# A change to a kernel

A Trainium2 kernel in raw Bass for eight cores. Each change is traced through the code before it is run; then its result is given, and at the end why.

## The inputs

From the reference program:

~~~python
kernel_name = 'mk_vit_tower_d1_tok_img4096_r4_a9e5e8'
~~~

The reference program's inputs, by name, type and shape, before any split over the cores:

~~~text
x: float32 [32, 64, 64, 2]
L0_tok_A_abslog: float32 [64, 64]
L0_tok_A_phase: float32 [64, 64]
L0_attn_Wq: float32 [1024, 4096]
L0_attn_Wk: float32 [1024, 1024]
L0_attn_Wv: float32 [1024, 1024]
L0_attn_Wo: float32 [4096, 1024]
L0_ffn_gate_w: float32 [8, 1024]
L0_ffn_base_w: float32 [1024, 1024]
L0_ffn_base_b: float32 [1024]
L0_ffn_lora_A: float32 [8, 16, 1024]
L0_ffn_lora_B: float32 [8, 1024, 16]
~~~

## The kernel

This version passes the check below. Parts that the changes do not touch are left out, as marked.

~~~python
from contextlib import ExitStack
import numpy as np
import concourse.bass as bass
from concourse import mybir
F32 = mybir.dt.float32
F16 = mybir.dt.float16
BF16 = mybir.dt.bfloat16
ALU = mybir.AluOpType
ACT = mybir.ActivationFunctionType
X = mybir.AxisListType.X
CORES = 8
P = 128
BATCH, POS, NST = 32, 64, 64
SEQS = BATCH // CORES
HID = 1024
HALF = HID // 2
TOK = SEQS * POS
TILES = TOK // P
KC = HID // P
HEADS, KVH, DH = 32, 8, 128
GRP = HEADS // KVH
H2 = GRP // 2
QW, KVW = GRP * DH, 2 * DH
GW = QW + KVW
# ... lines 25 to 33 left out
COARSE = 16
FINE = HID // COARSE
HH = P // NST
HJ = POS // HH
CHUNK = 8
CHUNKS = HJ // CHUNK
MC = COARSE + 1
MAGIC = 12582912.0
PI = float(np.pi)
PAIRS = KC // 2
AUX = ["ag"] + [("base", c) for c in range(KC)] + ["lb"]
AUX_PER_GROUP = 2
PIECES = []
for g in range(KVH):
    own = [("w", g, i) for i in range(PAIRS)]
# ... lines 49 to 55 stand in the diff
WO_RING = 6
WO_LAG = 4
WO_EARLY = 3
def wo_slot(m):
    return m % WO_EARLY if m < 3 * WO_EARLY else m % (2 * WO_EARLY)
def wo_before(m):
    return max((x for x in range(m) if wo_slot(x) == wo_slot(m)), default=None)
WO_AHEAD = 4
WO_TAIL = {(-1, "t"): [(0, 0, 0)], (0, "kvB"): [(0, 0, 1)], (0, "t"): [(0, 1, 0), (0, 1, 1)], (0, "s"): [(0, 2, 0), (0, 2, 1)],
           (0, "v"): [(0, 3, 0)], (1, "qa"): [(0, 3, 1)], (1, "pt"): [(1, 0, 0), (1, 0, 1)]}
WO_ORDER = []
for x in range(WO_AHEAD, WO_N + WO_LAG):
    WO_ORDER += ([(1, x - WO_LAG)] if x > WO_AHEAD else []) + ([(0, x)] if x < WO_N else [])
def constants():
# ... lines 70 to 77 left out
    mult = [FINE * a for a in range(COARSE)] + [1] + list(range(FINE))
    return {
# ... lines 80 to 83 left out
        "mult": np.broadcast_to(np.array(mult, np.float32), (P, len(mult))).copy(),
        "before": np.broadcast_to((np.arange(NE)[None, :] < np.arange(NE)[:, None]).astype(np.float32).reshape(1, NE * NE), (P, NE * NE)).copy(),
# ... lines 86 to 88 left out
class Region:
    def __init__(self, tensor, words):
        self.tensor, self.words, self.used = tensor, words, 0
    def take(self, *shape, dt=F32):
        n = int(np.prod(shape))
        w = n if dt == F32 else n // 2
        assert self.used + w <= self.words, (self.used, w, self.words)
        flat = self.tensor[:, self.used:self.used + w]
        self.used += w
        if dt != F32:
            flat = flat.bitcast(dt)
        names = "abcde"[:len(shape)]
        return flat.rearrange(f"p ({' '.join(names)}) -> p {' '.join(names)}", **dict(zip(names, shape)))
def positive(eng, sem, value):
    if value > 0:
        eng.wait_ge(sem, value)
# ... lines 105 to 132 stand in the diff
    outer = lambda ri, q: cf[:, ri, chunk(q)].unsqueeze(3).broadcast_to([P, CHUNK, SEQS, COARSE])
    inner = lambda tab, q: tab[:, chunk(q)].unsqueeze(2).broadcast_to([P, CHUNK, SEQS, COARSE])
    def multipliers(act):
        act.dma_start(mult, io["mult"]).then_inc(mult_in, 16)
    def sync(sp):
        sp.dma_start(params.rearrange("p a j -> p (a j)"), io["params"]).then_inc(params_in, 16)
        sp.dma_start(cs.rearrange("p r j c -> p (r j c)"), io["x"]).then_inc(c_in, 16)
# ... lines 140 to 261 stand in the diff
        frb, fib = (t.unsqueeze(2).broadcast_to([P, HJ, SEQS]) for t in (fr, fi))
        for out, x, y in ((0, frb, fib), (1, fib, frb)):
# ... lines 264 to 283 stand in the diff
        ("rows_done", "stats", "var_ready", "sd_ready", "rs_ready", "shift_ready", "x_t", "x_hi", "x_lo"))
    xn_ready = [sem(f"n_xn_ready{t}") for t in range(TILES)]
    kept_rows = [sem(f"kept{t}") for t in range(TILES)]
    m.x_split = x_lo
    TURNS = COARSE // 4
    B = Region(m.base, m.base_words)
    B.used = B.words - TILES * HID
    xn = B.take(TILES, HID)
    st, mv, sd, rs, shift = (m.sb(n, shape) for n, shape in
        (("n_st", [P, TILES, COARSE // TURNS, 6]), ("n_mv", [P, TILES, 2]), ("n_sd", [P, TILES, 1]), ("n_rs", [P, TILES, 1]), ("n_shift", [P, 1])))
    carry = m.sb("n_carry", [P, TILES])
    R = [m.bank[4 + i] for i in range(4)]
    pX = [[m.bank[2 * t + j][:].rearrange("p (c n) -> p c n", c=4) for j in range(2)] for t in range(TILES)]
    half = lambda j: slice(j * HALF, (j + 1) * HALF)
    def rows(pe):
        for hh in range(HH):
            pe.wait_ge(m.h_copied[hh], CHUNKS)
        for a in range(COARSE):
            last = nc.tensor.transpose(R[a // TURNS][:, (a % TURNS) * P:(a % TURNS + 1) * P], m.hT[:, a, :], m.ident[:])
            if a % TURNS == TURNS - 1:
                last.then_inc(rows_done, 1)
    def kept(t, i):
        n = TURNS * FINE
        return (m.ht[:, t, i * n:(i + 1) * n].rearrange("p (a b) -> p a b", a=TURNS),
                R[i][:].rearrange("p (a x b) -> p x a b", a=TURNS, x=HH)[:, t])
    def keep(act, t, i):
        act.wait_ge(rows_done, i + 1)
        dst, src = kept(t, i)
        nc.scalar.activation(dst, src, ACT.Copy).then_inc(kept_rows[t], 1)
    def moments(dve, t, i):
        n = TURNS * FINE
        dve.wait_ge(kept_rows[t], i + 1)
        nc.vector.bn_stats(st[:, t, i, :], m.ht[:, t, i * n:(i + 1) * n]).then_inc(stats, 1)
    def variances(dve):
        v = nc.vector
        dve.wait_ge(stats, TILES * COARSE // TURNS)
# ... lines 320 to 323 left out
    def root(act):
        act.wait_ge(var_ready, 1)
        nc.scalar.activation(sd[:], mv[:, :, 1:2], ACT.Sqrt, bias=m.eps[:]).then_inc(sd_ready, 1)
    def normalise(dve):
        v = nc.vector
        dve.wait_ge(sd_ready, 1)
        v.reciprocal(rs[:], sd[:]).then_inc(rs_ready, 1)
# ... lines 331 to 333 left out
        for j in range(2):
            v.tensor_scalar(xn[:, 0, half(j)], m.ht[:, 0, half(j)], mv[:, 0, 0:1], rs[:, 0, :], ALU.subtract, ALU.mult).then_inc(xn_ready[0], 1)
    def normalise_act(act):
        act.wait_ge(shift_ready, 1)
        for j in range(2):
            nc.scalar.activation(xn[:, 1, half(j)], m.ht[:, 1, half(j)], ACT.Identity, bias=shift[:], scale=rs[:, 1, :]).then_inc(xn_ready[1], 1)
# ... lines 340 to 346 left out
    def columns(x, t, j):
        return x[:, 4 * j:4 * j + 4, :].rearrange("p k (c x j) -> p x k c j", c=SEQS, x=HH)[:, t]
    def features(t, j):
        return pX[t][j].rearrange("p k (c j) -> p k c j", c=SEQS)
    def high(act, j):
        for t in range(TILES):
            act.wait_ge(x_t, TILES * j + t + 1)
            nc.scalar.activation(columns(m.xh, t, j), features(t, j), ACT.Copy).then_inc(x_hi, 1)
    def low(dve, j):
        for t in range(TILES):
            dve.wait_ge(x_hi, TILES * j + t + 1)
            nc.vector.tensor_tensor(columns(m.xl, t, j), features(t, j), columns(m.xh, t, j), ALU.subtract).then_inc(x_lo, 1)
    return dict(rows=rows, keep=keep, moments=moments, variances=variances, root=root,
                normalise=normalise, normalise_act=normalise_act, transposes=transposes,
                high=high, low=low)
def weights_stage(nc, io, m):
    sem = m.sem
    w_in = [sem(f"w_in{i}") for i in range(STAGE)]
    w_high, w_pool, w_vec = sem("w_high"), sem("w_pool"), sem("w_vec")
    ring = Region(m.stage, STAGE * SLOT).take(STAGE, SLOT)
    def parts(k):
        piece = PIECES[k]
        if piece[0] == "w":
            _, g, i = piece
            dst = [m.Wg[g % 2][x][:, 2 * i:2 * i + 2, :].rearrange("p k n -> p (k n)") for x in range(2)]
            src = io["wqkv"][g, :, 2 * i * GW:(2 * i + 2) * GW]
        elif piece[0] == "base":
            c = piece[1]
            dst, src = [m.BT[x][:, c, :] for x in range(2)], io["base"][c]
        elif piece == "ag":
            dst, src = [m.AG[x].rearrange("p k n -> p (k n)") for x in range(2)], io["ag"]
        else:
            dst, src = m.LB, io["lb"]
        return ring[:, k % STAGE, 0:src.shape[-1]], dst, src
    def split(eng, count):
        positive(eng, w_pool, sum(POOLED[:max(count, 0)]))
        positive(eng, w_vec, count - sum(POOLED[:max(count, 0)]))
    def load(eng, k):
        staged, _, src = parts(k)
        split(eng, k - STAGE + 1)
        eng.dma_start(staged, src).then_inc(w_in[k % STAGE], 16)
    def high(act, k):
        staged, dst, _ = parts(k)
        act.wait_ge(w_in[k % STAGE], 16 * (k // STAGE + 1))
        if PIECES[k][0] == "w":
            positive(act, m.q_done, (PIECES[k][1] - 1) * TILES)
        nc.scalar.activation(dst[0], staged, ACT.Copy).then_inc(w_high, 1)
    def low_pool(pool, k):
        staged, dst, _ = parts(k)
        pool.wait_ge(w_high, k + 1)
        nc.gpsimd.tensor_tensor(dst[1], staged, dst[0], ALU.subtract).then_inc(w_pool, 1)
    def low(dve, k):
        staged, dst, _ = parts(k)
        dve.wait_ge(w_high, k + 1)
        nc.vector.tensor_tensor(dst[1], staged, dst[0], ALU.subtract).then_inc(w_vec, 1)
    m.weights_split = split
    return dict(load=load, high=high, low=low, low_pool=low_pool)
def wo_weights_stage(nc, io, m):
    sem = m.sem
    wo_in = [sem(f"wo_in{i}") for i in range(2 * WO_EARLY)]
    wo_high, wo_low = sem("wo_high"), sem("wo_low")
    m.wo_used = sem("wo_used")
    N = 2 * HID
    D = Region(m.work, m.work_words)
    m.late = D.take(WO_EARLY, N)
    m.late_words = D.used
    early = Region(m.stage, STAGE * SLOT).take(WO_EARLY, N)
# ... lines 414 to 416 left out
    m.WoS = [[halves[i // per].take(N, dt=dt) for dt in PARTS] for i in range(WO_RING)]
    def low_done(eng, x):
        eng.wait_ge(wo_low, x + 1)
    def load(eng, x):
        slot, before = wo_slot(x), wo_before(x)
        if before is not None:
            low_done(eng, before)
        elif slot < WO_EARLY:
            m.weights_split(eng, len(PIECES))
        else:
            eng.wait_ge(m.o_copied, STEPS)
        turn = sum(wo_slot(y) == slot for y in range(x))
        eng.dma_start(slots[slot].rearrange("p (i n) -> p i n", i=2), io["wo"][x]).then_inc(wo_in[slot], 16)
    def high(act, x):
# ... lines 431 to 436 left out
        nc.scalar.activation(m.WoS[x % WO_RING][0], slots[slot], ACT.Copy).then_inc(wo_high, 1)
    def low(dve, x):
        slot, part = wo_slot(x), m.WoS[x % WO_RING]
        dve.wait_ge(wo_high, x + 1)
        nc.vector.tensor_tensor(part[1], slots[slot], part[0], ALU.subtract).then_inc(wo_low, 1)
    return dict(load=load, high=high, low=low, low_done=low_done)
def attention_stage(nc, io, m):
    sem, bank = m.sem, m.bank
    ident, rope, masks, cum, xh, xl = m.ident, m.rope, m.masks, m.cum, m.xh, m.xl
    W = Region(m.work, m.work_words)
    KV = W.take(2, TILES, KVW)
    K, V = KV[:, :, :, 0:DH], KV[:, :, :, DH:KVW]
    kx, gate, Ek, eGn = (W.take(TILES, DH) for _ in range(4))
    eG, KR, KD = (W.take(2, TILES, DH) for _ in range(3))
    kt1, kt2 = (W.take(TILES, 2, DH // 2) for _ in range(2))
    qnb, qsum, qrs = (W.take(2, GRP) for _ in range(3))
    knb, ksum, krs = (W.take(TILES) for _ in range(3))
    snb, ssum, srs = (W.take(2, 4) for _ in range(3))
    E, QR, QD = (W.take(2, GRP, DH) for _ in range(3))
    t1, t2 = (W.take(GRP, 2, DH // 2) for _ in range(2))
    QT, ET = W.take(2, 2, GRP, POS, dt=F16), W.take(2, GRP, POS)
    KRT, KDT = W.take(2, P, dt=F16), W.take(P)
    Es, PR = (W.take(2, 4, POS) for _ in range(2))
    PT = W.take(2, H2 * P)
    QP, KVP = bank[0:2], bank[2][:].rearrange("p (t d) -> p t d", t=TILES)
    TQ, TE = (bank[i][:].rearrange("p (h d) -> p h d", h=GRP) for i in (3, 4))
    KG = bank[5][:].rearrange("p (i d) -> p i d", i=4)
    G, KRP, KDP = KG[:, 0:TILES, :], KG[:, TILES, :], KG[:, TILES + 1, :]
    SC = bank[6][:, 0:4 * POS].rearrange("p (j t) -> p j t", j=4)
    LT = bank[6][:, 4 * POS:].rearrange("p (h t) -> p h t", h=GRP)
    OP = [bank[i][:, 0:GRP * POS].rearrange("p (h t) -> p h t", h=GRP) for i in (7, 4)]
    own = lambda b: slice(b * POS, (b + 1) * POS)
    kv_done, kv_copied, q_done = sem("kv_done"), sem("kv_copied"), sem("q_done")
    qmax_ready, q_read, qexp_done, q_roped, qrs_ready, q_decayed = (sem(n) for n in
        ("qmax_ready", "q_read", "qexp_done", "q_roped", "qrs_ready", "q_decayed"))
    kmax_ready, kexp_done, k_terms, k_roped, krs_ready, k_decayed = (sem(n) for n in
        ("kmax_ready", "kexp_done", "k_terms", "k_roped", "krs_ready", "k_decayed"))
    kabs_done, knegexp_done, kln_done, gate_ready, G_done, eG_done = (sem(n) for n in
        ("kabs_done", "knegexp_done", "kln_done", "gate_ready", "G_done", "eG_done"))
    t_done, kt_done, qt_copied, kt_high, kt_copied, qt_low = (sem(n) for n in
        ("t_done", "kt_done", "qt_copied", "kt_high", "kt_copied", "qt_low"))
    sc_done, smax_ready, sexp_done, srs_ready, p_ready = (sem(n) for n in
        ("sc_done", "smax_ready", "sexp_done", "srs_ready", "p_ready"))
    pt_done, pt_copied, o_done, o_copied = (sem(n) for n in ("pt_done", "pt_copied", "o_done", "o_copied"))
    mask_ready = sem("mask_ready")
# ... lines 482 to 498 left out
    def tensor(pe, beside):
        mm = nc.tensor.matmul
        def project(out, g, t, cols, chunks):
            tok = slice(t * P, (t + 1) * P)
            for c in chunks:
                wv = [m.Wg[g % 2][i][:, c, cols] for i in range(2)]
                mm(out, xh[:, c, tok], wv[0], start=(c == 0), stop=False, skip_group_check=True)
                mm(out, xh[:, c, tok], wv[1], start=False, stop=False, skip_group_check=True)
                last = mm(out, xl[:, c, tok], wv[0], start=False, stop=(c == KC - 1), skip_group_check=True)
            return last
        def kv(g, t, pieces=range(PAIRS)):
            positive(pe, kv_copied, g)
            for i in pieces:
# ... lines 512 to 514 left out
                last = project(KVP[:, t, :], g, t, slice(QW, GW), range(2 * i, 2 * i + 2))
            if PAIRS - 1 in pieces:
# ... lines 517 to 521 left out
        def kv_first(g):
            if g + 1 < KVH:
                kv(g + 1, 0, range(PAIRS // 2))
        def kv_first_rest(g):
            if g + 1 < KVH:
                kv(g + 1, 0, range(PAIRS // 2, PAIRS))
        def transposes(n, p):
# ... lines 529 to 533 left out
            positive(pe, qt_copied, 2 * n)
            positive(pe, kt_copied, n)
            positive(pe, qt_low, n)
            positive(pe, o_copied, n - 1)
# ... lines 538 to 544 left out
        def q(n, p, chunks):
            return project(QP[p][:], n // TILES, n % TILES, slice(0, QW), chunks)
# ... lines 547 to 597 left out
    def scalar(act, beside):
# ... lines 599 to 613 left out
        def kv_copy(g):
# ... lines 615 to 619 left out
            a(KV[:, g % 2], KVP, ACT.Copy).then_inc(kv_copied, 1)
        def gates(g):
# ... lines 622 to 625 left out
            a(kx, kx, ACT.Exp, scale=-1.0).then_inc(knegexp_done, 1)
            act.wait_ge(knegexp_done, g + 1)
            a(kx, kx, ACT.Ln, bias=1.0).then_inc(kln_done, 1)
# ... lines 629 to 634 left out
        def t_copy(n, p):
# ... lines 636 to 638 left out
            a(KDT, KDP, ACT.Copy).then_inc(kt_high, 1)
            act.wait_ge(t_done, n + 1)
            for src, dst in ((TQ, QT[:, 0]), (TE, ET)):
                a(dst.rearrange("p b h t -> p h b t"), src[:].rearrange("p h (b t) -> p h b t", b=2), ACT.Copy).then_inc(qt_copied, 1)
        def decays(g):
# ... lines 644 to 647 left out
            a(eGn, G, ACT.Exp, scale=-1.0).then_inc(eG_done, 1)
        def o_copy(n, p):
            act.wait_ge(o_done, 2 * (n + 1))
            g, t = n // TILES, n % TILES
            for b in range(2):
                dst = m.oT[:, :, g * GRP:(g + 1) * GRP, (2 * t + b) * HJ:(2 * t + b + 1) * HJ]
# ... lines 654 to 658 left out
    def vector(dve, beside):
        v = nc.vector
        def rope_tab(table, dims):
            for _ in range(len(dims) - len(table.shape)):
                table = table.unsqueeze(1)
            return table.broadcast_to(dims)
        cos, sines = rope[:, 0, :], rope[:, 1:3, :]
        def q_max(n, p):
            dve.wait_ge(q_done, n + 1)
            positive(dve, qexp_done, n - 1)
            v.tensor_reduce(qnb[:, p, :], QP[p][:].rearrange("p (h d) -> p h d", h=GRP), X, ALU.max, negate=True).then_inc(qmax_ready, 1)
        def q_rope(n, p):
            q4 = QP[p][:].rearrange("p (h x d) -> p h x d", h=GRP, x=2)
            dims = [P, GRP, 2, DH // 2]
            dve.wait_ge(qexp_done, n + 1)
            positive(dve, q_roped, n)
            v.tensor_tensor(t1[:], q4, rope_tab(cos, dims), ALU.mult)
            v.tensor_tensor(t2[:, :, ::-1, :], q4, rope_tab(sines, dims), ALU.mult).then_inc(q_read, 1)
            dve.wait_ge(q_read, n + 1)
            positive(dve, t_done, n - 1)
            v.tensor_tensor(QR[:, p].rearrange("p h d -> p (h d)"), t1[:].rearrange("p h x d -> p (h x d)"),
                            t2[:].rearrange("p h x d -> p (h x d)"), ALU.add).then_inc(q_roped, 1)
        def q_decay(n, p):
# ... lines 682 to 684 left out
            v.reciprocal(qrs[:, p, :], qsum[:, p, :]).then_inc(qrs_ready, 1)
            dve.wait_ge(qrs_ready, n + 1)
            positive(dve, t_done, n - 1)
# ... lines 688 to 690 left out
        def s_max(n, p):
            dve.wait_ge(sc_done, n + 1)
            positive(dve, sexp_done, n - 1)
            v.tensor_reduce(snb[:, p, :], SC, X, ALU.max, negate=True).then_inc(smax_ready, 1)
        def s_prob(n, p):
            dve.wait_ge(sexp_done, n + 1)
            v.reciprocal(srs[:, p, :], ssum[:, p, :]).then_inc(srs_ready, 1)
            dve.wait_ge(srs_ready, n + 1)
            positive(dve, pt_done, n - 1)
            v.tensor_tensor(PR[:, p], Es[:, p], srs[:, p, :].unsqueeze(2).broadcast_to([P, 4, POS]), ALU.mult).then_inc(p_ready, 1)
        def k_rope(g):
# ... lines 702 to 705 left out
            positive(dve, kexp_done, g)
            v.tensor_reduce(knb, Kg, X, ALU.max, negate=True).then_inc(kmax_ready, 1)
            positive(dve, k_roped, g)
# ... lines 709 to 711 left out
            positive(dve, t_done, TILES * (g - 1))
            v.tensor_tensor(KR[:, g % 2].rearrange("p t d -> p (t d)"), kt1[:].rearrange("p t x d -> p (t x d)"),
                            kt2[:].rearrange("p t x d -> p (t x d)"), ALU.add).then_inc(k_roped, 1)
            dve.wait_ge(kln_done, g + 1)
            positive(dve, G_done, g)
            v.scalar_tensor_tensor(gate, Kg, 0.0, kx, ALU.min, ALU.subtract).then_inc(gate_ready, 1)
        def t_low(n, p):
            dve.wait_ge(kt_high, n + 1)
            v.tensor_tensor(KRT[:, 1, :], KRP, KRT[:, 0, :], ALU.subtract).then_inc(kt_copied, 1)
            dve.wait_ge(qt_copied, 2 * n + 1)
            v.tensor_tensor(QT[:, 1].rearrange("p b h t -> p h b t"), TQ[:].rearrange("p h (b t) -> p h b t", b=2),
                            QT[:, 0].rearrange("p b h t -> p h b t"), ALU.subtract).then_inc(qt_low, 1)
        def k_decay(g):
            dve.wait_ge(kexp_done, g + 1)
            dve.wait_ge(eG_done, g + 1)
            v.reciprocal(krs, ksum).then_inc(krs_ready, 1)
            dve.wait_ge(krs_ready, g + 1)
            positive(dve, t_done, TILES * (g - 1))
# ... lines 730 to 732 left out
        def pt_mask(n, p):
            dve.wait_ge(pt_done, n + 1)
            positive(dve, o_done, 2 * (n - 1))
            v.scalar_tensor_tensor(PT[:, p, :].rearrange("p (h t) -> p h t", h=GRP), LT, BIG,
                                   masks[:, 1, :].unsqueeze(1).broadcast_to([P, GRP, POS]), ALU.min, ALU.mult).then_inc(pt_copied, 1)
# ... lines 738 to 741 left out
    return dict(tensor=tensor, scalar=scalar, vector=vector, constants_low=constants_low)
def output_stage(nc, io, m, wo):
    sem, bank = m.sem, m.bank
    D = Region(m.work, m.work_words)
    D.used = m.late_words
    xn, lw = D.take(TILES, HID), D.take(TILES, NE, RANK)
    x2h, x2l = D.take(TILES, KC, P, dt=F16), D.take(TILES, KC, P, dt=F16)
    lwh, lwl = D.take(TILES, P, dt=F16), D.take(TILES, P, dt=F16)
    st, mv, sd, rs = D.take(TILES, 2, 6), D.take(TILES, 2), D.take(TILES, 1), D.take(TILES, 1)
    carry = D.take(1)
    lg, ew, sel, rank, wf = (D.take(TILES, NE) for _ in range(5))
    gt, eq = D.take(TILES, NE, NE), D.take(TILES, NE, NE)
    top, ntop, wsum, wr = (D.take(TILES, 1) for _ in range(4))
    Y = [[bank[0], bank[1]], [bank[3], bank[2]]]
    XT = [bank[i][:].rearrange("p (c n) -> p c n", c=4) for i in (5, 6)]
    F = [[bank[7], bank[4]], [bank[3], bank[2]]]
    LG, LWT = bank[0], bank[1]
    y_done = [sem(f"y_done{t}") for t in range(TILES)]
    h2_ready, stats, var_ready, sd_ready, rs_ready, xn_ready, hb_ready = (sem("o_" + n) for n in
        ("h2_ready", "stats", "var_ready", "sd_ready", "rs_ready", "xn_ready", "hb_ready"))
    x_t, x_hi, x_lo, lg_done, top_ready, ew_ready, lw_ready, lw_t, lw_hi, lw_lo, f_done, fin_ready, out_done = (sem("o_" + n) for n in
        ("x_t", "x_hi", "x_lo", "lg_done", "top_ready", "ew_ready", "lw_ready", "lw_t", "lw_hi", "lw_lo", "f_done", "fin_ready", "out_done"))
    link, link2 = sem("o_link"), sem("o_link2")
    cols = lambda y: slice(y * HALF, (y + 1) * HALF)
    def project(pe, t, x, ys=(0, 1)):
        for y in ys:
# ... lines 768 to 777 left out
            for i in range(2):
                head = 2 * x + i
                for part in range(2):
                    w = m.WoS[x % WO_RING][part][:, i * HID + y * HALF:i * HID + (y + 1) * HALF]
# ... lines 782 to 787 left out
    def x_transpose(pe, t):
# ... lines 789 to 792 left out
        positive(pe, x_lo, t)
# ... lines 794 to 796 left out
    def gates(pe, t):
        pe.wait_ge(x_lo, t + 1)
        pe.wait_ge(h2_ready, t + 1)
        positive(pe, lw_ready, t)
# ... lines 801 to 806 left out
    def base(pe, t, y):
        mm = nc.tensor.matmul
        if t == 0:
            pe.wait_ge(m.o_copied, STEPS)
            m.weights_split(pe, len(PIECES))
# ... lines 812 to 815 left out
    def lw_transpose(pe, t):
        pe.wait_ge(lw_ready, t + 1)
        positive(pe, lw_lo, t)
# ... lines 819 to 825 left out
    def root(act, t):
        act.wait_ge(var_ready, t + 1)
        nc.scalar.activation(sd[:, t, :], mv[:, t, 1:2], ACT.Sqrt, bias=m.eps[:]).then_inc(sd_ready, 1)
    def high(act, t):
        act.wait_ge(x_t, t + 1)
        for j in range(2):
            nc.scalar.activation(x2h[:, t, 4 * j:4 * j + 4, :], XT[j], ACT.Copy).then_inc(x_hi, 1)
    def weigh(act, t):
        act.wait_ge(top_ready, t + 1)
        nc.scalar.activation(ew[:, t, :], lg[:, t, :], ACT.Exp, bias=ntop[:, t, :]).then_inc(ew_ready, 1)
    def lw_high(act, t):
        act.wait_ge(lw_t, t + 1)
        nc.scalar.activation(lwh[:, t, :], LWT[:, 0:P], ACT.Copy).then_inc(lw_hi, 1)
    v = nc.vector
    def residual(dve, t):
        dve.wait_ge(y_done[t], 1)
        for y in range(2):
            hs = m.ht[:, t, cols(y)]
            v.tensor_tensor(hs, Y[t][y][:], hs, ALU.add).then_inc(h2_ready if y else stats, 1)
# ... lines 845 to 851 left out
    def normalise(dve, t):
        dve.wait_ge(sd_ready, t + 1)
        v.reciprocal(rs[:, t, :], sd[:, t, :]).then_inc(rs_ready, 1)
        dve.wait_ge(rs_ready, t + 1)
        dve.wait_ge(var_ready, t + 1)
        v.tensor_scalar(xn[:, t, :], m.ht[:, t, :], mv[:, t, 0:1], rs[:, t, :], ALU.subtract, ALU.mult).then_inc(xn_ready, 1)
    def add_bias(pool, t):
        pool.wait_ge(xn_ready, t + 1)
        nc.gpsimd.tensor_tensor(m.ht[:, t, :], m.ht[:, t, :], m.bias[:], ALU.add).then_inc(hb_ready, 1)
    def low(dve, t):
        for j in range(2):
            dve.wait_ge(x_hi, 2 * t + j + 1)
            last = v.tensor_tensor(x2l[:, t, 4 * j:4 * j + 4, :], XT[j], x2h[:, t, 4 * j:4 * j + 4, :], ALU.subtract)
        last.then_inc(x_lo, 1)
    def gating(dve, t):
        dve.wait_ge(lg_done, t + 1)
        count = [6 * t]
        def step(ins):
            count[0] += 1
            ins.then_inc(link, 1)
            dve.wait_ge(link, count[0])
# ... lines 873 to 875 left out
        me, other = l.unsqueeze(2).broadcast_to([P, NE, NE]), l.unsqueeze(1).broadcast_to([P, NE, NE])
# ... lines 877 to 880 left out
        step(v.tensor_tensor(gt[:, t], gt[:, t], eq[:, t], ALU.add))
        step(v.tensor_reduce(rank[:, t, :], gt[:, t], X, ALU.add))
        step(v.tensor_scalar(sel[:, t, :], rank[:, t, :], 1.5, None, ALU.is_lt))
    def weights(dve, t):
        dve.wait_ge(ew_ready, t + 1)
        count = [4 * t]
        def step(ins):
            count[0] += 1
            ins.then_inc(link2, 1)
            dve.wait_ge(link2, count[0])
        step(v.tensor_tensor(ew[:, t, :], ew[:, t, :], sel[:, t, :], ALU.mult))
        step(v.tensor_reduce(wsum[:, t, :], ew[:, t, :], X, ALU.add))
        step(v.reciprocal(wr[:, t, :], wsum[:, t, :]))
        step(v.tensor_scalar(wf[:, t, :], ew[:, t, :], wr[:, t, :], LORA_SCALE, ALU.mult, ALU.mult))
        v.tensor_tensor(lw[:, t], LG[:, 0:ER].rearrange("p (e r) -> p e r", e=NE), wf[:, t, :].unsqueeze(2).broadcast_to([P, NE, RANK]),
                        ALU.mult).then_inc(lw_ready, 1)
    def lw_low(dve, t):
        dve.wait_ge(lw_hi, t + 1)
        v.tensor_tensor(lwl[:, t, :], LWT[:, 0:P], lwh[:, t, :], ALU.subtract).then_inc(lw_lo, 1)
    def finish(dve, t):
        dve.wait_ge(hb_ready, t + 1)
        for y in range(2):
            dve.wait_ge(f_done, 2 * t + y + 1)
            hs = m.ht[:, t, cols(y)]
            v.tensor_tensor(hs, F[t][y][:], hs, ALU.add).then_inc(fin_ready, 1)
# ... lines 906 to 911 left out
    return dict(project=project, x_transpose=x_transpose, gates=gates, base=base, lw_transpose=lw_transpose, lora=lora,
                           root=root, high=high, weigh=weigh, lw_high=lw_high, residual=residual, normalise=normalise,
                           add_bias=add_bias, low=low, gating=gating, weights=weights, lw_low=lw_low, finish=finish,
                           store=store, stored=stored)
def build(nc, io):
    with ExitStack() as ctx:
        m = Names()
        m.sb = lambda name, shape, dt=F32: ctx.enter_context(nc.sbuf_tensor(name, shape, dt))
        m.sem = lambda name: ctx.enter_context(nc.semaphore(name))
        m.work_words, m.base_words = 12800, KC * HID
        m.work, m.base = m.sb("work", [P, m.work_words]), m.sb("base_parts", [P, m.base_words])
        m.stage = m.sb("stage", [P, STAGE * SLOT])
        m.Wg_words = [m.sb(f"group{i}", [P, KC * GW]) for i in range(2)]
        m.oT_words = m.sb("oT", [P, TILES * HEADS * P // 2])
        m.Wg = [[r.take(KC, GW, dt=dt) for dt in PARTS] for r in (Region(w, KC * GW) for w in m.Wg_words)]
        base = Region(m.base, m.base_words)
        m.BT = [base.take(KC, HID, dt=dt) for dt in PARTS]
        m.hT = Region(m.oT_words, COARSE * SEQS * HJ).take(COARSE, SEQS * HJ)
        m.oT = m.oT_words[:].bitcast(BF16).rearrange("p (t h n) -> p t h n", t=TILES, h=HEADS)
        m.ht = m.sb("h_rows", [P, TILES, HID])
        m.xh, m.xl = m.sb("x_high", [P, KC, TOK], F16), m.sb("x_low", [P, KC, TOK], F16)
        m.AG = [m.sb(f"ag_part{i}", [P, KC, AGW], dt)[:] for i, dt in enumerate(PARTS)]
        m.LB = [m.sb(f"lb_part{i}", [P, HID], dt)[:] for i, dt in enumerate(PARTS)]
# ... lines 935 to 941 stand in the diff
        norm = norm_stage(nc, io, m)
        m.q_done = None
        wts = weights_stage(nc, io, m)
        att = attention_stage(nc, io, m)
        wo = wo_weights_stage(nc, io, m)
        out = output_stage(nc, io, m, wo)
        highs, lows, aside = {}, {}, []
        for g in range(2, KVH):
            n = (g - 1) * TILES
            w = [SPLIT_BY[("w", g, i)] - 1 for i in range(PAIRS)]
            aux = list(range(w[1] + 1, w[2]))
# ... lines 953 to 959 left out
        def _(sp):
            tok["sync"](sp)
            sp.dma_start(m.ident[:], io["ident"]).then_inc(m.ident_in, 16)
            for k in range(PAIRS):
                wts["load"](sp, k)
            sp.dma_start(m.rope[:].rearrange("p a b -> p (a b)"), io["rope"]).then_inc(m.consts_in, 16)
            sp.dma_start(m.masks[:].rearrange("p a b -> p (a b)"), io["masks"]).then_inc(m.consts_in, 16)
            sp.dma_start(m.cum[:], io["cum"]).then_inc(m.consts_in, 16)
            sp.dma_start(m.before[:].rearrange("p a b -> p (a b)"), io["before"]).then_inc(late_in, 16)
            sp.dma_start(m.bias[:], io["base_b"].rearrange("(a n) -> a n", a=1).broadcast_to([P, HID])).then_inc(late_in, 16)
            for k in range(PAIRS, len(PIECES)):
                wts["load"](sp, k)
            for x in range(WO_N):
                wo["load"](sp, x)
            for t in range(TILES):
                out["store"](sp, t)
            out["stored"](sp)
# ... lines 977 to 987 stand in the diff
                wts["low_pool"](pool, k)
            pool.wait_ge(late_in, 32)
            for t in range(TILES):
                out["add_bias"](pool, t)
        @block.tensor
        def _(pe):
            tok["tensor"](pe)
            pe.wait_ge(m.ident_in, 16)
            norm["rows"](pe)
            norm["transposes"](pe)
# ... lines 998 to 1006 left out
            out["base"](pe, 0, 0)
            out["x_transpose"](pe, 1)
            out["lw_transpose"](pe, 0)
            out["base"](pe, 0, 1)
            out["lora"](pe, 0)
            out["gates"](pe, 1)
            out["base"](pe, 1, 0)
            out["lw_transpose"](pe, 1)
            out["base"](pe, 1, 1)
            out["lora"](pe, 1)
# ... lines 1017 to 1042 stand in the diff
                for x in wo_highs.get((n, name), []):
                    wo["high"](act, x)
            for i in range(PAIRS):
                wts["high"](act, SPLIT_BY[("w", 1, i)] - 1)
            att["scalar"](act, between)
            for x in range(WO_RING, WO_N):
                wo["high"](act, x)
            act.preload_act_table_set("sqrt_and_others")
            out["root"](act, 0)
            out["high"](act, 0)
            out["root"](act, 1)
            out["weigh"](act, 0)
            out["high"](act, 1)
            out["lw_high"](act, 0)
            out["weigh"](act, 1)
            out["lw_high"](act, 1)
# ... lines 1059 to 1073 stand in the diff
                for k in lows.get((n, name), []):
                    wts["low"](dve, k)
                for x in wo_lows.get((n, name), []):
                    wo["low"](dve, x)
            for i in range(PAIRS):
                wts["low"](dve, SPLIT_BY[("w", 1, i)] - 1)
            att["vector"](dve, between)
            for x in range(WO_RING, WO_N):
                wo["low"](dve, x)
            dve.wait_ge(late_in, 32)
            out["residual"](dve, 0)
            out["normalise"](dve, 0)
            out["low"](dve, 0)
# ... lines 1087 to 1090 left out
            out["low"](dve, 1)
# ... lines 1092 to 1097 left out
def kernel(x, L0_tok_A_abslog, L0_tok_A_phase, L0_attn_Wq, L0_attn_Wk, L0_attn_Wv, L0_attn_Wo, L0_ffn_gate_w, L0_ffn_base_w,
# ... lines 1099 to 1101 left out
    flat = np.ascontiguousarray
# ... lines 1103 to 1108 left out
    shared = {
# ... lines 1110 to 1115 left out
        "params": poles.reshape(2, HH, HJ, NST).transpose(1, 3, 0, 2).reshape(P, 2 * HJ),
    }
    shared = {k: flat(a) for k, a in {**shared, **constants()}.items()}
    C = np.asarray(x).reshape(CORES, SEQS, HH, HJ, NST, 2).transpose(0, 2, 4, 5, 3, 1).reshape(CORES, P, 2 * HJ * SEQS)
    maps = [{**shared, "x": flat(C[i])} for i in range(CORES)]
    nc = Bacc("TRN2", target_bir_lowering=False, num_devices=1)
    io = {k: nc.dram_tensor(f"in_{k}", a.shape, mybir.dt.from_np(a.dtype), kind="ExternalInput").ap() for k, a in maps[0].items()}
    io["out"] = nc.dram_tensor("out_rows", (TOK, HID), F32, kind="ExternalOutput").ap()
    build(nc, io)
    maps = [{f"in_{k}": a for k, a in one.items()} for one in maps]
    done = run_bass_kernel_spmd(nc, maps, core_ids=list(range(CORES)))
    rows = np.concatenate([done.results[i]["out_rows"].reshape(1, HH, SEQS, HJ, HID) for i in range(CORES)], axis=0)
    return rows.transpose(0, 2, 1, 3, 4).reshape(BATCH, POS, HID)
~~~

## The check

Each version is built for the chip and then run in the instruction-level simulator with its race detector on. The run must end, and the outputs must be finite and agree with the reference within bounds. A version can fail by a data race, a semaphore race, a deadlock, NaN or inf, wrong values, a read of memory that it has not written, or a refusal by the build. The simulator fills memory that was never written with NaN and refuses most reads of bytes that still belong to an earlier tile.

## Change 1, to the kernel above

~~~diff
--- before.py
+++ after.py
@@ -49,7 +49,7 @@
     aux = AUX[(g - 2) * AUX_PER_GROUP:(g - 1) * AUX_PER_GROUP] if g > 1 else []
     PIECES += own[:2] + aux + own[2:]
 SPLIT_BY = {a: k + 1 for k, a in enumerate(PIECES)}
-POOLED = [a[0] != "w" or a[1] == 0 for a in PIECES]
+POOLED = [a[0] != "w" for a in PIECES]
 STAGE = 4
 SLOT = 2 * GW
 WO_N = HEADS // 2
@@ -105,28 +105,39 @@
 def tokens_stage(nc, io, m):
     sem = m.sem
     params_in, mult_in, c_in = sem("params_in"), sem("mult_in"), sem("c_in")
-    dec_arg, coarse_turns, fine_turns, mags, dec_done, coarse_trig, fine_trig = (sem("t_" + n) for n in
-        ("dec_arg", "coarse_turns", "fine_turns", "mags", "dec_done", "coarse_trig", "fine_trig"))
-    link, coeffs, coarse_done, fine_re, fine_im, g_pool, g_re, g_im = (sem("t_" + n) for n in
-        ("link", "coeffs", "coarse_done", "fine_re", "fine_im", "g_pool", "g_re", "g_im"))
+    mult_kept, angles, rounds, coarse_turns, fine_turns = (sem("t_" + n) for n in
+        ("mult_kept", "angles", "rounds", "coarse_turns", "fine_turns"))
+    dec_arg, dec_done, mags, coarse_trig, fine_trig = (sem("t_" + n) for n in
+        ("dec_arg", "dec_done", "mags", "coarse_trig", "fine_trig"))
+    link, powers_done, pre_kept, coeffs, fine_re, fine_im, q3_ready, g_pool, g_re, g_im = (sem("t_" + n) for n in
+        ("link", "powers_done", "pre_kept", "coeffs", "fine_re", "fine_im", "q3_ready", "g_pool", "g_re", "g_im"))
     h_done = sem("h_done")
     m.h_copied = [sem(f"h_copied{hh}") for hh in range(HH)]
+    m.tokens_made = g_im
     A = Region(m.work, m.work_words)
     params, cs = A.take(2, HJ), A.take(2, HJ, SEQS)
     mult = A.take(MC + FINE)
     u, small = A.take(HJ), A.take(11, HJ)
     t1, c1, d1, s1 = (A.take(HJ, MC) for _ in range(4))
-    pre, pim = (A.take(HJ, COARSE) for _ in range(2))
+    pre = A.take(HJ, COARSE)
     t2, c2, d2, s2 = (A.take(HJ, FINE) for _ in range(4))
     prod, cf = A.take(2, HJ, SEQS), A.take(2, HJ, SEQS)
     B = Region(m.base, m.base_words)
     gre, gim = (B.take(HJ, SEQS, COARSE) for _ in range(2))
-    q1, q2, q3, q4 = (B.take(CHUNK, SEQS, COARSE) for _ in range(4))
+    q1, q4 = (B.take(CHUNK, SEQS, COARSE) for _ in range(2))
+    q3 = B.take(2, CHUNK, SEQS, COARSE)
     own = lambda hh: slice(hh * NST, (hh + 1) * NST)
-    pH = [[m.bank[CHUNKS * hh + q][own(hh)].rearrange("p (j c a) -> p j c a", j=CHUNK, c=SEQS) for q in range(CHUNKS)] for hh in range(HH)]
+    pH = lambda q, hh: m.bank[2 * (q % 2) + hh][own(hh)].rearrange("p (j c a) -> p j c a", j=CHUNK, c=SEQS)
+    multP = m.bank[3][:, 0:MC + FINE]
+    CUT = HALF // MC
+    coarse_cut = ((slice(0, CUT), m.bank[0]), (slice(CUT, HJ), m.bank[6]))
+    fineP = [m.bank[i][:].rearrange("p (j n) -> p j n", j=CHUNK) for i in (1, 2, 4, 5)]
+    preP, pimP = (m.bank[i][:].rearrange("p (j n) -> p j n", j=HJ) for i in (4, 5))
+    cosP = lambda q: m.bank[6 + q % 2][:].rearrange("p (j n) -> p j n", j=CHUNK)
+    q2P = lambda q: m.bank[6 + q % 2][:].rearrange("p (j c a) -> p j c a", j=CHUNK, c=SEQS)
     chunk = lambda q: slice(q * CHUNK, (q + 1) * CHUNK)
-    mf = mult[:, MC:MC + FINE].unsqueeze(1).broadcast_to([P, CHUNK, FINE])
-    mc = mult[:, 0:MC].unsqueeze(1).broadcast_to([P, HJ, MC])
+    fine_of = lambda x: x[:, MC:MC + FINE].unsqueeze(1).broadcast_to([P, CHUNK, FINE])
+    coarse_of = lambda x: x[:, 0:MC].unsqueeze(1).broadcast_to([P, HJ, MC])
     la, ph = params[:, 0, :], params[:, 1, :]
     by_fine = lambda x, q: x[:, chunk(q)].unsqueeze(2).broadcast_to([P, CHUNK, FINE])
     by_coarse = lambda x: x.unsqueeze(2).broadcast_to([P, HJ, MC])
@@ -140,122 +151,154 @@
     def decays(pool):
         pool.wait_ge(params_in, 16)
         pool.wait_ge(mult_in, 16)
-        nc.gpsimd.tensor_tensor(d1, by_coarse(la), mc, ALU.mult).then_inc(dec_arg, 1)
+        nc.gpsimd.tensor_tensor(d1, by_coarse(la), coarse_of(mult), ALU.mult).then_inc(dec_arg, 1)
         for q in range(CHUNKS):
-            nc.gpsimd.tensor_tensor(d2[:, chunk(q), :], by_fine(la, q), mf, ALU.mult).then_inc(dec_arg, 1)
-    def powers(pool):
-        pool.wait_ge(dec_done, 1)
-        pool.wait_ge(coarse_trig, 1)
-        nc.gpsimd.tensor_tensor(pim, s1[:, :, 0:COARSE], d1[:, :, 0:COARSE], ALU.mult).then_inc(coarse_done, 1)
-        nc.gpsimd.tensor_tensor(pre, c1[:, :, 0:COARSE], d1[:, :, 0:COARSE], ALU.mult).then_inc(coarse_done, 1)
+            nc.gpsimd.tensor_tensor(d2[:, chunk(q), :], by_fine(la, q), fine_of(mult), ALU.mult).then_inc(dec_arg, 1)
     def factors(pool, q):
-        pool.wait_ge(coeffs, 1)
-        pool.wait_ge(coarse_done, 2)
+        pool.wait_ge(coeffs, 2)
+        pool.wait_ge(pre_kept, 1)
         positive(pool, g_im, q)
-        nc.gpsimd.tensor_tensor(q3, outer(0, q), inner(pim, q), ALU.mult)
         nc.gpsimd.tensor_tensor(q4, outer(1, q), inner(pre, q), ALU.mult).then_inc(g_pool, 1)
         pool.wait_ge(fine_trig, q + 1)
         pool.wait_ge(dec_done, q + 2)
         nc.gpsimd.tensor_tensor(s2[:, chunk(q), :], s2[:, chunk(q), :], d2[:, chunk(q), :], ALU.mult).then_inc(fine_im, 1)
+        pool.wait_ge(g_pool, q + 1)
+        pool.wait_ge(q3_ready, q + 1)
+        nc.gpsimd.tensor_tensor(gim[:, chunk(q)], q3[:, q % 2], q4, ALU.add).then_inc(g_im, 1)
     def tensor(pe):
         for q in range(CHUNKS):
             pe.wait_ge(g_re, q + 1)
             pe.wait_ge(g_im, q + 1)
             pe.wait_ge(fine_re, q + 1)
             pe.wait_ge(fine_im, q + 1)
+            for hh in range(HH):
+                positive(pe, m.h_copied[hh], q - 1)
             for jj in range(CHUNK):
                 j = q * CHUNK + jj
                 for i, (w, e) in enumerate(((gre, c2), (gim, s2))):
                     for hh in range(HH):
-                        last = nc.tensor.matmul(pH[hh][q][:, jj].rearrange("p c a -> p (c a)"), e[own(hh), j, :],
+                        last = nc.tensor.matmul(pH(q, hh)[:, jj].rearrange("p c a -> p (c a)"), e[own(hh), j, :],
                                                 w[own(hh), j].rearrange("p c a -> p (c a)"), start=(i == 0), stop=(i == 1),
                                                 skip_group_check=True)
             last.then_inc(h_done, 1)
+    a = nc.scalar.activation
+    def keep_multipliers(act):
+        act.wait_ge(mult_in, 16)
+        a(multP, mult, ACT.Copy).then_inc(mult_kept, 1)
+    def round_coarse(act):
+        act.wait_ge(angles, 1)
+        for js, to in coarse_cut:
+            n = (js.stop - js.start) * MC
+            last = a(to[:, 0:n].rearrange("p (j n) -> p j n", n=MC), t1[:, js, :], ACT.Identity, bias=m.magic[:])
+        last.then_inc(rounds, 1)
+    def round_fine(act, q):
+        act.wait_ge(angles, q + 2)
+        a(fineP[q], t2[:, chunk(q), :], ACT.Identity, bias=m.magic[:]).then_inc(rounds, 1)
     def decay_coarse(act):
         act.wait_ge(dec_arg, 1)
-        nc.scalar.activation(d1, d1, ACT.Exp).then_inc(dec_done, 1)
+        a(d1, d1, ACT.Exp).then_inc(dec_done, 1)
     def decay_fine(act):
         for q in range(CHUNKS):
             act.wait_ge(dec_arg, q + 2)
-            nc.scalar.activation(d2[:, chunk(q), :], d2[:, chunk(q), :], ACT.Exp).then_inc(dec_done, 1)
+            a(d2[:, chunk(q), :], d2[:, chunk(q), :], ACT.Exp).then_inc(dec_done, 1)
     def trig_coarse(act):
-        a = nc.scalar.activation
         act.wait_ge(coarse_turns, 1)
         a(c1, t1, ACT.Abs).then_inc(mags, 1)
         a(s1, t1, ACT.Sin, scale=-2 * PI)
         act.wait_ge(mags, 1)
         a(c1, c1, ACT.Sin, bias=m.halfpi[:], scale=-2 * PI).then_inc(coarse_trig, 1)
     def trig_fine(act, q):
-        a = nc.scalar.activation
         act.wait_ge(fine_turns, q + 1)
         a(c2[:, chunk(q), :], t2[:, chunk(q), :], ACT.Abs).then_inc(mags, 1)
-        a(s2[:, chunk(q), :], t2[:, chunk(q), :], ACT.Sin, scale=-2 * PI)
+        a(s2[:, chunk(q), :], t2[:, chunk(q), :], ACT.Sin, scale=2 * PI)
         act.wait_ge(mags, q + 2)
-        a(c2[:, chunk(q), :], c2[:, chunk(q), :], ACT.Sin, bias=m.halfpi[:], scale=-2 * PI).then_inc(fine_trig, 1)
+        positive(act, g_re, q - 1)
+        a(cosP(q), c2[:, chunk(q), :], ACT.Sin, bias=m.halfpi[:], scale=-2 * PI).then_inc(fine_trig, 1)
+    def keep_powers(act):
+        act.wait_ge(powers_done, 1)
+        a(pre, preP, ACT.Copy).then_inc(pre_kept, 1)
     def copied(q, hh):
-        return m.hT[own(hh)].rearrange("p a (c j) -> p j c a", c=SEQS)[:, chunk(q)], pH[hh][q]
+        return m.hT[own(hh)].rearrange("p a (c j) -> p j c a", c=SEQS)[:, chunk(q)], pH(q, hh)
     def copy(act, q, hh):
         act.wait_ge(h_done, q + 1)
         dst, src = copied(q, hh)
-        nc.scalar.activation(dst, src, ACT.Copy).then_inc(m.h_copied[hh], 1)
+        a(dst, src, ACT.Copy).then_inc(m.h_copied[hh], 1)
     def copy_dve(dve, q, hh):
         dve.wait_ge(h_done, q + 1)
+        if q:
+            dve.wait_ge(m.h_copied[hh], q)
         dst, src = copied(q, hh)
         nc.vector.tensor_copy(dst, src).then_inc(m.h_copied[hh], 1)
     def vector(dve):
         v = nc.vector
         count = [0]
+        flat = lambda x: x.rearrange("p j n -> p (j n)")
         def done(ins):
             count[0] += 1
             ins.then_inc(link, 1)
             return count[0]
         def after(c):
             dve.wait_ge(link, c)
-        def reduced(t, k, angle, by, signal):
-            after(done(v.tensor_tensor(t, angle, by, ALU.mult)))
-            after(done(v.tensor_scalar(k, t, MAGIC, None, ALU.add)))
-            f = lambda x: x.rearrange("p j n -> p (j n)")
-            v.scalar_tensor_tensor(f(t), f(k), MAGIC, f(t), ALU.subtract, ALU.subtract).then_inc(signal, 1)
-        def fine(q):
-            reduced(t2[:, chunk(q), :], c2[:, chunk(q), :], by_fine(u, q), mf, fine_turns)
-        def fine_real(q):
+        def angle(q):
+            v.tensor_tensor(t2[:, chunk(q), :], by_fine(u, q), fine_of(multP), ALU.mult).then_inc(angles, 1)
+        def turn(q):
+            dve.wait_ge(angles, q + 2)
+            dve.wait_ge(rounds, q + 2)
+            t = flat(t2[:, chunk(q), :])
+            v.scalar_tensor_tensor(t, flat(fineP[q]), MAGIC, t, ALU.subtract, ALU.subtract).then_inc(fine_turns, 1)
+        def turn_coarse():
+            dve.wait_ge(angles, 1)
+            dve.wait_ge(rounds, 1)
+            for js, at in coarse_cut:
+                t = flat(t1[:, js, :])
+                last = v.scalar_tensor_tensor(t, at[:, 0:(js.stop - js.start) * MC], MAGIC, t, ALU.subtract, ALU.subtract)
+            last.then_inc(coarse_turns, 1)
+        def factor(q):
+            v.tensor_tensor(q1, outer(0, q), inner(preP, q), ALU.mult)
             dve.wait_ge(fine_trig, q + 1)
             dve.wait_ge(dec_done, q + 2)
-            v.tensor_tensor(c2[:, chunk(q), :], c2[:, chunk(q), :], d2[:, chunk(q), :], ALU.mult).then_inc(fine_re, 1)
-        def factor(q):
-            positive(dve, g_re, q)
-            v.tensor_tensor(q1, outer(0, q), inner(pre, q), ALU.mult)
-            after(done(v.tensor_tensor(q2, outer(1, q), inner(pim, q), ALU.mult)))
-            v.tensor_tensor(gre[:, chunk(q)], q1, q2, ALU.subtract).then_inc(g_re, 1)
-            fine_real(q)
-            dve.wait_ge(g_pool, q + 1)
-            f = lambda x: x.rearrange("p j c a -> p (j c a)")
-            v.scalar_tensor_tensor(f(gim[:, chunk(q)]), f(q3), -1.0, f(q4), ALU.mult, ALU.subtract).then_inc(g_im, 1)
+            v.tensor_tensor(c2[:, chunk(q), :], cosP(q), d2[:, chunk(q), :], ALU.mult).then_inc(fine_re, 1)
+            dve.wait_ge(fine_re, q + 1)
+            after(done(v.tensor_tensor(q2P(q), outer(1, q), inner(pimP, q), ALU.mult)))
+            v.tensor_tensor(gre[:, chunk(q)], q1, q2P(q), ALU.subtract).then_inc(g_re, 1)
+            positive(dve, g_im, q - 1)
+            v.tensor_tensor(q3[:, q % 2], outer(0, q), inner(pimP, q), ALU.mult).then_inc(q3_ready, 1)
+            dve.wait_ge(g_re, q + 1)
         dve.wait_ge(params_in, 16)
         after(done(v.tensor_scalar(u, ph, 1 / (2 * PI), None, ALU.mult)))
-        dve.wait_ge(mult_in, 16)
-        reduced(t1, c1, by_coarse(u), mc, coarse_turns)
-        fine(0)
-        fine(1)
+        dve.wait_ge(mult_kept, 1)
+        v.tensor_tensor(t1, by_coarse(u), coarse_of(multP), ALU.mult).then_inc(angles, 1)
+        angle(0)
+        angle(1)
+        turn_coarse()
+        angle(2)
+        angle(3)
         dve.wait_ge(coarse_turns, 1)
         ar, ai, w, den, den2, n1, n2, n3, n4, fr, fi = (small[:, i, :] for i in range(11))
-        v.tensor_scalar(w, t1[:, :, COARSE], -2 * PI, None, ALU.mult)
-        c = done(v.tensor_tensor(den, la, la, ALU.mult))
-        after(c)
-        v.tensor_tensor(den2, w, w, ALU.mult)
+        v.tensor_tensor(den, la, la, ALU.mult)
+        after(done(v.tensor_scalar(w, t1[:, :, COARSE], -2 * PI, None, ALU.mult)))
+        after(done(v.tensor_tensor(den2, w, w, ALU.mult)))
+        after(done(v.tensor_tensor(den, den, den2, ALU.add)))
+        v.reciprocal(den, den).then_inc(coeffs, 1)
+        turn(0)
+        turn(1)
         dve.wait_ge(dec_done, 1)
         dve.wait_ge(coarse_trig, 1)
         v.tensor_tensor(ai, s1[:, :, COARSE], d1[:, :, COARSE], ALU.mult)
         after(done(v.tensor_tensor(ar, c1[:, :, COARSE], d1[:, :, COARSE], ALU.mult)))
         after(done(v.tensor_scalar(ar, ar, 1.0, None, ALU.subtract)))
+        turn(2)
+        turn(3)
+        dve.wait_ge(fine_turns, CHUNKS)
+        v.tensor_tensor(preP, c1[:, :, 0:COARSE], d1[:, :, 0:COARSE], ALU.mult).then_inc(powers_done, 1)
+        v.tensor_tensor(pimP, s1[:, :, 0:COARSE], d1[:, :, 0:COARSE], ALU.mult)
         v.tensor_tensor(n1, ar, la, ALU.mult)
         v.tensor_tensor(n2, ai, w, ALU.mult)
         v.tensor_tensor(n3, ai, la, ALU.mult)
-        v.tensor_tensor(n4, ar, w, ALU.mult)
-        after(done(v.tensor_tensor(den, den, den2, ALU.add)))
-        after(done(v.reciprocal(den, den)))
+        after(done(v.tensor_tensor(n4, ar, w, ALU.mult)))
         v.tensor_tensor(n1, n1, n2, ALU.add)
         after(done(v.tensor_tensor(n3, n3, n4, ALU.subtract)))
+        dve.wait_ge(coeffs, 1)
         v.scalar_tensor_tensor(fr, n1, 2.0, den, ALU.mult, ALU.mult)
         after(done(v.scalar_tensor_tensor(fi, n3, 2.0, den, ALU.mult, ALU.mult)))
         dve.wait_ge(c_in, 16)
@@ -264,20 +307,16 @@
             v.tensor_tensor(cf[:, out], cs[:, 0], x, ALU.mult)
             c = done(v.tensor_tensor(prod[:, out], cs[:, 1], y, ALU.mult))
         after(c)
-        v.tensor_tensor(cf[:, 0], cf[:, 0], prod[:, 0], ALU.subtract).then_inc(link, 1)
-        count[0] += 1
+        v.tensor_tensor(cf[:, 0], cf[:, 0], prod[:, 0], ALU.subtract)
         v.tensor_tensor(cf[:, 1], cf[:, 1], prod[:, 1], ALU.add).then_inc(coeffs, 1)
-        after(count[0])
-        dve.wait_ge(coeffs, 1)
-        dve.wait_ge(coarse_done, 2)
+        dve.wait_ge(coeffs, 2)
+        dve.wait_ge(powers_done, 1)
+        dve.wait_ge(pre_kept, 1)
         for q in range(CHUNKS):
             factor(q)
-            if q + 2 < CHUNKS:
-                fine(q + 2)
-            if q >= 2:
-                copy_dve(dve, q - 2, 1)
-    return dict(multipliers=multipliers, sync=sync, decays=decays, powers=powers, factors=factors, tensor=tensor, decay_coarse=decay_coarse, decay_fine=decay_fine,
-                trig_coarse=trig_coarse, trig_fine=trig_fine, copy=copy, copy_dve=copy_dve, vector=vector)
+    return dict(multipliers=multipliers, sync=sync, decays=decays, factors=factors, tensor=tensor, keep_multipliers=keep_multipliers,
+                round_coarse=round_coarse, round_fine=round_fine, decay_coarse=decay_coarse, decay_fine=decay_fine,
+                trig_coarse=trig_coarse, trig_fine=trig_fine, keep_powers=keep_powers, copy=copy, copy_dve=copy_dve, vector=vector)
 def norm_stage(nc, io, m):
     sem = m.sem
     rows_done, stats, var_ready, sd_ready, rs_ready, shift_ready, x_t, x_hi, x_lo = (sem("n_" + n) for n in
@@ -935,7 +974,7 @@
         m.ident, m.rope, m.masks = m.sb("ident", [P, P]), m.sb("rope", [P, 3, DH // 2]), m.sb("masks", [P, 2, POS])
         m.identb, m.maskb = m.sb("ident_bf16", [P, P], BF16), m.sb("mask_bf16", [P, POS], BF16)
         m.cum, m.before, m.bias = m.sb("cum", [P, P]), m.sb("before", [P, NE, NE]), m.sb("bias", [P, HID])
-        m.eps, m.halfpi = m.sb("eps", [P, 1]), m.sb("halfpi", [P, 1])
+        m.eps, m.halfpi, m.magic = m.sb("eps", [P, 1]), m.sb("halfpi", [P, 1]), m.sb("magic", [P, 1])
         m.bank = [ctx.enter_context(nc.psum_tensor(f"bank{i}", [P, HALF], F32)) for i in range(8)]
         m.consts_in, m.ident_in, late_in, small = m.sem("consts_in"), m.sem("ident_in"), m.sem("late_in"), m.sem("small")
         tok = tokens_stage(nc, io, m)
@@ -977,11 +1016,8 @@
         @block.gpsimd
         def _(pool):
             tok["decays"](pool)
-            tok["powers"](pool)
             for q in range(CHUNKS):
                 tok["factors"](pool, q)
-            for k in range(PAIRS):
-                wts["low_pool"](pool, k)
             att["constants_low"](pool)
             for n, k in aside:
                 pool.wait_ge(m.q_done, n + 1)
@@ -1017,26 +1053,35 @@
         @block.scalar
         def _(act):
             tok["multipliers"](act)
+            tok["keep_multipliers"](act)
+            tok["round_coarse"](act)
             tok["decay_coarse"](act)
+            for q in range(2):
+                tok["round_fine"](act, q)
             tok["trig_coarse"](act)
-            for q in range(2):
-                tok["trig_fine"](act, q)
+            for q in range(2, CHUNKS):
+                tok["round_fine"](act, q)
+            tok["trig_fine"](act, 0)
+            tok["keep_powers"](act)
+            tok["trig_fine"](act, 1)
             tok["decay_fine"](act)
             for q in range(2, CHUNKS):
                 tok["trig_fine"](act, q)
             act.preload_act_table_set("sqrt_and_others")
-            for k in range(PAIRS):
-                wts["high"](act, k)
             for q in range(CHUNKS):
                 tok["copy"](act, q, 0)
+                if q < CHUNKS - 1:
+                    tok["copy"](act, q, 1)
+                    wts["high"](act, q)
+            wts["high"](act, CHUNKS - 1)
             for i in range(4):
                 for t in range(TILES):
                     norm["keep"](act, t, i)
             norm["root"](act)
             norm["normalise_act"](act)
-            act.preload_act_table_set("natural_log_exp_and_others")
             norm["high"](act, 0)
             norm["high"](act, 1)
+            act.preload_act_table_set("natural_log_exp_and_others")
             def between(n, name):
                 for k in highs.get((n, name), []):
                     wts["high"](act, k)
@@ -1059,15 +1104,19 @@
         @block.vector
         def _(dve):
             nc.vector.memset(m.halfpi[:], PI / 2)
+            nc.vector.memset(m.magic[:], MAGIC)
             nc.vector.memset(m.eps[:], EPS).then_inc(small, 1)
             tok["vector"](dve)
-            for q in range(CHUNKS - 2, CHUNKS):
-                tok["copy_dve"](dve, q, 1)
+            for k in range(2):
+                wts["low"](dve, k)
+            tok["copy_dve"](dve, CHUNKS - 1, 1)
+            wts["low"](dve, 2)
             for i in range(4):
                 for t in range(TILES):
                     norm["moments"](dve, t, i)
             norm["variances"](dve)
             norm["normalise"](dve)
+            wts["low"](dve, PAIRS - 1)
             for j in range(2):
                 norm["low"](dve, j)
             def between(n, name):
~~~

### Trace

1. Hunks in order.
 - `POOLED` drops the group 0 pieces.
 - `tokens_stage` names: new semaphores, no `pim`, `q3` doubled. PSUM views are `multP` (bank 3), `coarse_cut` (0, 6), `fineP` (1, 2, 4, 5), `preP`/`pimP` (4, 5), `cosP`/`q2P` (6, 7) and `pH` (0 to 3).
 - Pool: `powers` removed, `factors` now forms `gim`.
 - PE waits on `h_copied`.
 - ACT gains multiplier keeping, rounding and `keep_powers`. The sign in `s2` flips, and cosine goes to PSUM.
 - DVE is rewritten around `angle`, `turn` and `factor`. `copy_dve` gains a wait.
 - `m.magic` is added.
 - Engine programs: group 0 lows move from Pool to DVE, highs interleave with copies, a table preload moves.

2. Shapes. HH = 128/64 = 2, HJ = 32, CHUNKS = 4, MC = 17 and CUT = 512//17 = 30. Bank 0 takes 30·17 = 510 words and bank 6 takes 2·17 = 34. `fineP` needs 8·64 = 512, `preP` 32·16 = 512, and `q2P` 8·4·16 = 512; each fills one bank exactly. In `m.base`, gre and gim use 4096 words, q1 and q4 1024, and q3 1024: 6144. `xn` starts at 8192 − 2048 = 6144, so nothing overlaps.

3. Operand legality. Does an added DVE instruction take two PSUM inputs? `factor` reads SBUF `outer` with `preP` or `pimP`, `cosP` with SBUF `d2`, and `q1` with `q2P`. `turn` reads `fineP` with SBUF `t`; `angle` reads SBUF `u` with `multP`. At most one each, as the Trainium skill's PSUM page asks. PSUM writes are fp32.

4. Start-up. ACT waits `mult_in` 16, then fills `multP`; DVE waits `mult_kept` 1. `round_coarse` waits `angles` 1, whose increment sits on a DVE instruction after the memset of `m.magic`. Is that enough? ScalarE and VectorE queues are strict FIFO in the Trainium skill's PSUM page. The angle product also follows an explicit `link` wait. `halfpi` uses the same arrangement with a later signal, so the new bias has a writer ahead of its reader.

5. Rounding. `angles` goes coarse 1, then q+2 per chunk. `round_fine(q)` waits `angles, q + 2` and brings `rounds` to q+2. `turn(q)` waits both at q+2, so ACT has read `t2` before DVE rewrites it. For q = 0 it is 2, for q = 3 it is 5. ACT's order is coarse, fine 0, 1, `trig_coarse`, fine 2, 3. `trig_coarse` needs `coarse_turns`, which DVE issues before `angle(2)`. No cycle.

6. Banks 4 and 5. Can `preP` or `pimP` overwrite `fineP[2]` or `fineP[3]` too early? DVE executes `dve.wait_ge(fine_turns, CHUNKS)` first, so all four turns have finished. `keep_powers` reads bank 4 after `powers_done` 1 while DVE writes bank 5, a different bank. DVE then waits `pre_kept` 1 before `factor` reads bank 4. `pimP` carries no increment, but its reader is DVE after `coeffs` 2, raised by a later DVE instruction.

7. Banks 6 and 7. `cosP(0)` replaces the bank 6 coarse remainder after ACT has waited `coarse_turns`. In `factor(0)`, `fine_trig` 1 precedes the read of `cosP(0)`; `fine_re` 1 precedes `q2P(0)`; `link` precedes `gre`. Does ACT's `cosP(2)` collide? `positive(act, g_re, q - 1)` is 1 for q = 2, so `q2P(0)` has been read. DVE is then in bank 7 or in 4 and 5. For q = 3 the value is 2.

8. Deadlock around the same loop. `factor(0)` needs `dec_done` 2, and `decay_fine` comes after `trig_fine(1)`, which needs no `g_re`. Only then does `trig_fine(2)` wait for `g_re` 1. Pool supplies all `dec_arg` before `factors`. The chain advances.

9. Pool. `q4` is rewritten after `g_im` q; `gim` waits `g_pool` q+1 and `q3_ready` q+1. DVE reuses `q3[q % 2]` after `g_im` q−1: for q = 2 that is 1, meaning `gim(0)` has read slot 0; for q = 3 it is 2. `s2` waits for the later cosine's `fine_trig` and for `dec_done` q+2. Pool's wait for `coeffs` 2 can be met only after both ordered DVE increments.

10. Signs. A turn gives round(x) − x. Old `s2` was +sin with `gim = -q3 - q4`. New `scale=2 * PI` gives −sin with `gim = q3 + q4`. The product is unchanged. The coarse sine keeps its scale. `den` is still la² + w², reciprocated, awaited through `coeffs` 1 before `fr`.

11. PE and copies. q = 0 uses banks 0 and 1, q = 1 uses 2 and 3. At q = 2, `h_copied` must be 1 for each half; at q = 3 it must be 2. Earlier temporaries there finished before `g_re` 1. The two row halves use different banks, so no row tiles share one. For `h_copied[1]`, ACT makes 1, 2, 3 and DVE waits 3 before adding 4, so increments cannot swap. `rows` waits for 4 on both before touching banks 4 to 7; `g_re` 4 and `g_im` 4 lie beneath that, covering every reader of `preP`, `pimP` and `q2P`.

12. Weights. With group 0 unpooled, `split` for counts 1 to 4 asks `w_vec` 1 to 4 and no `w_pool`. DVE issues lows 0, 1, 2, 3 and then group 1, in piece order. `low(1)` needs `w_high` 2, issued after ACT's q = 1 copies; `copy_dve(3, 1)` needs ACT's q = 2 copy; neither ACT step needs those DVE instructions. `high(3)` precedes `keep`, so `low(3)` after `normalise` is satisfied. Load 7 needs `low(3)`, and ACT reaches piece 7 only after the norm work. The kv and `constants_low` waits lie partly in left-out lines.

13. Tables. `Copy` and `Identity` are among the filler functions the Trainium skill places in every set, so moving the exp/ln preload after `norm["high"]` does not leave them without a table. The preload still precedes attention.

14. Weighing. No fault stands. The riskiest access is ACT's write of `cosP(2)` into the bank that held `q2P(0)`; `positive(act, g_re, q - 1)` closes it. The forecast is a pass, with remaining doubt in the unseen wait lines.

Verdict before the run: it passes the check (chance of passing: 85 in 100).

### Result

The version passed the check. It also gave the right result on a Trainium2 chip.

## Why change 1 passed

A near version failed with a data race:

~~~text
RaceCondition: Single-core race (core 0)
WRITE(bank4) without proper synchronization with prior op READ(bank4) which is DVE instruction #22, but this WRITE is only synchronized with DVE instructions through #21.
Prior Instruction I-3576 : DVE TensorScalarPtr wait:S[t_rounds]>=4 out=[dt.float32@work_set+4497:[[12800, 128], [1, 512]]] in=[dt.float32@bank4_set:[[512, 128], [1, 512]], 12582912, dt.float32@work_set+4497:[[12800, 128], [1, 512]]] op0=AluOpType.subtract reverse0=False op1=AluOpType.subtract reverse1=False apply_transpose=False is_tensor_scalar_addr=False is_scalar_tensor_tensor=True is_tensor_tensor_scan=False negate_second_output=False  update:S[t_fine_turns]++1
[cut]
~~~

From that version to this one:

~~~diff
--- before.py
+++ after.py
@@ -290,4 +290,5 @@
         turn(2)
         turn(3)
+        dve.wait_ge(fine_turns, CHUNKS)
         v.tensor_tensor(preP, c1[:, :, 0:COARSE], d1[:, :, 0:COARSE], ALU.mult).then_inc(powers_done, 1)
         v.tensor_tensor(pimP, s1[:, :, 0:COARSE], d1[:, :, 0:COARSE], ALU.mult)
~~~

The place most easily broken is bank 4, which changes owner on the Vector engine itself. `fineP[2]` is bank 4 and `fineP[3]` is bank 5; `preP` and `pimP` reuse those two banks. `turn(2)` reads `fineP[2]`, and soon after, DVE writes `preP`.

Queue order does not settle this. The detector, as the message shows, does not count a prior Vector instruction as finished by queue order alone; the Trainium skill's VectorE page likewise says DRAIN does not make a same-engine read-after-write safe. That page measures no write after a read, which is this case.

The line that holds it is `dve.wait_ge(fine_turns, CHUNKS)`: each `turn` adds one to `fine_turns`, so 4 means all four have completed, those on banks 4 and 5 included.

The near version lacks exactly that line. Its message names a WRITE(bank4) against I-3576, a DVE read of bank4 that waits `t_rounds` >= 4 and increments `t_fine_turns`. Since `turn(q)` waits `rounds` at q + 2, that is `turn(2)`. The write was ordered only through DVE instruction #21, the reader being #22. The message cuts off the writer, but the code gives it: the `preP` product is the next write of bank 4 after `turn(2)`, and without the added line the last DVE wait before it that orders new DVE work, the `link` wait on the subtraction that forms `ar`, covers exactly DVE instruction #21 by count.

The trace in hindsight. The forecast was right. Step 6 decided it: it asked whether `preP` could overwrite `fineP[2]` too early and closed it with the wait the near version lacks. Step 14 ranked `cosP(2)` over `q2P(0)` as riskiest; that access is closed by `g_re` 1, while the tested failure lay at bank 4.

Step 12's "ACT reaches piece 7 only after the norm work" holds too: pieces 4 to 7 are group 1, whose highs ACT issues after `norm["high"]`, and load 7 waits for `w_vec` 4.

Recounted: 510 and 34 words, 6144 in `m.base`, `rounds` 2 to 5, `h_copied` 1 and 2 all agree. The pass settles the doubt left over the kv and `constants_low` waits, which rested on left-out lines.

To carry over. When a change lets one engine reuse a PSUM bank for a new value, check that a wait or an explicit drain covers that same engine's last read of the old value, and for a wait count which increment covers that read.
